# A change to a kernel

A Trainium2 kernel in Tile. Each change is traced through the code before it is run; then its result is given, and at the end why.

## The inputs

From the reference program:

~~~python
kernel_name = 'mk_decoder_preln_d1_seqx_r4_18aae9'
~~~

The reference program's inputs, by name, type and shape:

~~~text
x: float32 [4, 1024, 256]
ctx_1024: float32 [4, 77, 256]
mask_SxS2_ik0: int32 [1024, 77]
L0_attn_w_qkv: float32 [256, 768]
L0_attn_w_out: float32 [256, 256]
L0_xattn_Wq: float32 [256, 256]
L0_xattn_bq: float32 [256]
L0_xattn_Wk: float32 [256, 256]
L0_xattn_bk: float32 [256]
L0_xattn_Wv: float32 [256, 256]
L0_xattn_bv: float32 [256]
L0_xattn_Wo: float32 [256, 256]
L0_xattn_bo: float32 [256]
L0_ffn_clip_x: float32 [1]
L0_ffn_clip_down: float32 [1]
L0_ffn_w_gate: float32 [704, 256]
L0_ffn_w_up: float32 [704, 256]
L0_ffn_w_down: float32 [256, 704]
~~~

## The kernel

This version passes the check below. Parts that the changes do not touch are left out, as marked.

~~~python
from contextlib import ExitStack
import concourse.bass as bass
import concourse.tile as tile
from concourse import mybir
from concourse._compat import with_exitstack
from concourse.masks import make_identity
F32 = mybir.dt.float32
BF16 = mybir.dt.bfloat16
I32 = mybir.dt.int32
I8 = mybir.dt.int8
AF = mybir.ActivationFunctionType
ALU = mybir.AluOpType
AX = mybir.AxisListType
PSUM = bass.MemoryType.PSUM
P = 128
NEG = -1.0e30
QMAX = 127.0
EPS = 1e-5
@with_exitstack
def decoder_layer(
    ctx: ExitStack,
    tc: tile.TileContext,
# ... lines 23 to 41 left out
):
    nc = tc.nc
    B, S, D = x.shape
    SK = ctx_in.shape[1]
    FF = w_gate.shape[0]
    NT = S // P
    NC = D // P
    H, HD, SL = 16, 16, 32
    NP = 2
    NS = 2
    NJ = 4
    NH = 2
    HT = NT // NH
    HS = S // NH
    NF = (FF + P - 1) // P
    FR = [min(P, FF - i * P) for i in range(NF)]
    QSCALE = 1.0 / HD**0.5
    const = ctx.enter_context(tc.tile_pool(name="const", bufs=1))
    xpool = ctx.enter_context(tc.tile_pool(name="xpool", bufs=1))
    fw = ctx.enter_context(tc.tile_pool(name="fw", bufs=1))
    small = ctx.enter_context(tc.tile_pool(name="small", bufs=3))
    xb = [xpool.tile([P, NT, D], F32, name=f"x{b}", tag=f"x{b}") for b in range(B)]
    def load_x(b, hf):
        nc.sync.dma_start(
            out=xb[b][:, hf * HT : (hf + 1) * HT, :],
            in_=x[b, hf * HS : (hf + 1) * HS, :].rearrange("(t p) d -> p t d", p=P),
        )
    w_pool = ctx.enter_context(tc.tile_pool(name="w_pool", bufs=1))
    w_s = w_pool.tile([P, NC, 3 * D], F32, name="w_s")
    wo_s = w_pool.tile([P, NC, D], F32, name="wo_s")
# ... lines 72 to 77 left out
        for hf in range(NH):
            load_x(b, hf)
    ident = const.tile([P, P], F32, name="ident")
    make_identity(nc, ident)
    ident_bf = const.tile([P, P], BF16, name="ident_bf")
    nc.vector.tensor_copy(ident_bf, ident)
    nokey = const.tile([P, 1], F32, name="nokey")
    neghalf = const.tile([P, NT], F32, name="neghalf")
    nc.gpsimd.memset(neghalf, -0.5)
    sig = []
    for i, clip in enumerate((clip_x, clip_down)):
        sg = const.tile([P, 1], F32, name=f"sig{i}")
        nc.scalar.dma_start(out=sg, in_=clip.partition_broadcast(P))
        nc.scalar.activation(sg, sg, AF.Exp, scale=-1.0)
        sig.append(sg)
    def sigmoids():
        for sg in sig:
            nc.vector.tensor_scalar(sg, sg, 1.0, None, ALU.add)
            nc.vector.reciprocal(sg, sg)
    mv3 = const.tile([P, B, NT, 2], F32, name="mv3")
    rs3 = const.tile([P, B, NT], F32, name="rs3")
    xmax = const.tile([P, B * NT], F32, name="xmax")
    wgT = fw.tile([P, NC, FF], BF16, name="wgT")
    wuT = fw.tile([P, NC, FF], BF16, name="wuT")
    wdT = fw.tile([P, NF, D], BF16, name="wdT")
    gsc = fw.tile([P, NF], F32, name="gsc")
    usc = fw.tile([P, NF], F32, name="usc")
    dsc = fw.tile([P, NC], F32, name="dsc")
    dsc_row = fw.tile([P, D], F32, name="dsc_row")
    nc.gpsimd.memset(gsc, 0.0)
    nc.gpsimd.memset(usc, 0.0)
    def begin_rstd(mv):
        n = mv.shape[1]
        ve = small.tile([P, NT], F32, name="ve")[:, :n]
        nc.vector.tensor_scalar(ve, mv[:, :, 1], EPS, None, ALU.add)
        r0 = small.tile([P, NT], F32, name="r0")[:, :n]
        nc.gpsimd.tensor_tensor(r0, ve, neghalf[:, :n], ALU.pow)
        return ve, r0
    def end_rstd(begun, r):
        ve, r0 = begun
        n = ve.shape[1]
        a = small.tile([P, NT], F32, name="nra")[:, :n]
        nc.vector.tensor_tensor(a, r0, r0, ALU.mult)
        c = small.tile([P, NT], F32, name="nrc")[:, :n]
        nc.vector.scalar_tensor_tensor(c, a, -0.5, ve, ALU.mult, ALU.mult)
        nc.vector.scalar_tensor_tensor(r, c, 1.5, r0, ALU.add, ALU.mult)
    class Stats:
        def __init__(self, b, hf, mv, rs):
            self.b, self.t0 = b, hf * HT
            self.mv, self.rs = mv, rs
        def tiles(self, i0, i1, then=False):
            st = small.tile([P, HT, 6], F32, name="bnst")
            for i in range(i0, i1):
                nc.vector.bn_stats(st[:, i, :], xb[self.b][:, self.t0 + i, :])
            for i in range(i0, i1):
                nc.vector.bn_aggr(self.mv[:, i, :], st[:, i, :])
            if then:
                self.begun = begin_rstd(self.mv)
        def end(self):
            end_rstd(self.begun, self.rs)
    with ExitStack() as att:
        att.enter_context(tc.manual_schedule(engines=None))
        wp = att.enter_context(tc.tile_pool(name="wp", bufs=1))
        stage = att.enter_context(tc.tile_pool(name="stage", bufs=2))
        work = att.enter_context(tc.tile_pool(name="work", bufs=2))
        ps_b = att.enter_context(tc.tile_pool(name="ps_b", bufs=8, space=PSUM))
        def bank(name):
            return ps_b.tile([P, 512], F32, name=name, tag="b")
        rows, qrows, onerow = [], [], []
        for o in range(NS):
            m = wp.tile([P, 1], F32, name=f"rows{o}")
            w = wp.tile([P, 1], F32, name=f"onerow{o}")
            for dst, first, n in ((m, o * HD, HD), (w, (1 - o) * HD, 1)):
                at = stage.tile([P, NJ, HD], F32, name="at", tag="at", bufs=4)
# ... lines 152 to 160 left out
                )
                nc.vector.tensor_reduce(dst, at, AX.XY, ALU.max)
            q = wp.tile([P, 1], F32, name=f"qrows{o}")
            nc.vector.tensor_scalar(q, m, QSCALE, None, ALU.mult)
            rows.append(m)
            qrows.append(q)
            onerow.append(w)
        ones = wp.tile([1, P], F32, name="ones")
        nc.gpsimd.memset(ones, 1.0)
        f = stage.tile([P, 2, P], F32, name="cb_f", tag="stage")
# ... lines 171 to 180 left out
        cown = wp.tile([P, 2, P], BF16, name="cown")
        nc.vector.tensor_copy(cown, f)
        cboth = wp.tile([P, 2 * P], BF16, name="cboth")
        nc.vector.memset(cboth, 0.0)
        nc.vector.tensor_copy(cboth[:, P:], f[:, 0, :])
        def slot_of(v, h):
            return v.rearrange("p h e -> p (h e)")[:, h * (HD + 1) : h * (HD + 1) + SL]
        vtiles = []
        for i in range(5):
            t = wp.tile([P, 2, H + 1, HD + 1], F32, name=f"vt{i}")
            nc.gpsimd.memset(t, 1.0)
            vtiles.append(t)
        turn = {"v": 0}
        def next_of(key, tiles):
            turn[key] += 1
            return tiles[(turn[key] - 1) % len(tiles)]
        wq_s, wk_s, wv_s = (w_s[:, :, i * D : (i + 1) * D] for i in range(3))
        wq_x = wp.tile([P, NC, D], F32, name="wq_x")
        wo_x = wp.tile([P, NC, D], F32, name="wo_x")
        kx = wp.tile([P, NP, NS, B * SK], F32, name="kx")
        vx = wp.tile([SK, B, H + 1, HD + 1], F32, name="vx")
        mb_n = wp.tile([P, NT, SK], BF16, name="mb_n")
        mb_t = wp.tile([SK, S], BF16, name="mb_t")
        bq_p = wp.tile([P, NP, NS], F32, name="bq_p")
        bk_p = wp.tile([P, NP, NS], F32, name="bk_p")
        bv_r = wp.tile([1, D], F32, name="bv_r")
        bo_b = wp.tile([P, D], F32, name="bo_b")
        def prep_cross():
            wx, cT, raws = {}, [], {}
            def load_biases():
                with nc.allow_non_contiguous_dma(reason="256-element biases"):
                    for name, src in (("q", bq), ("k", bk)):
                        raws[name] = small.tile([P, NP], F32, name="raw_b")
                        nc.sync.dma_start(out=raws[name], in_=src.rearrange("(g p) -> p g", p=P))
                nc.sync.dma_start(out=bv_r, in_=bv.rearrange("(o d) -> o d", o=1))
                nc.sync.dma_start(out=bo_b, in_=bo.partition_broadcast(P))
            def biases():
                for name, dst, by, plus in (("q", bq_p, qrows, None), ("k", bk_p, rows, onerow)):
                    for o in range(NS):
                        nc.vector.tensor_scalar(dst[:, :, o], raws[name], by[o], None, ALU.mult)
                        if plus is not None:
                            nc.vector.tensor_scalar(
                                dst[:, :, o], dst[:, :, o], plus[o], None, ALU.add
                            )
            def transposed(w, name, dst=None):
                def load():
                    raws[name] = stage.tile([P, NC, D], F32, name="raw_w", tag="stage")
                    nc.sync.dma_start(out=raws[name], in_=w.rearrange("(c p) i -> p c i", p=P))
                def turn():
                    wx[name] = dst
                    if dst is None:
                        wx[name] = work.tile([P, NC, D], F32, name=name, tag="wkv", bufs=1)
                    for ic in range(NC):
# ... lines 234 to 240 left out
                        nc.vector.tensor_copy(wx[name][:, ic, :], ps[:, 0:D])
                return [load, turn]
            def load_context():
                raws["c"] = stage.tile([SK, B, D], F32, name="craw", tag="stage")
                nc.sync.dma_start(out=raws["c"], in_=ctx_in.rearrange("b k d -> k b d"))
            def context():
                for c in range(NC):
                    t = work.tile([P, B, SK], F32, name="cT", tag="cT", bufs=2)
                    ps = bank("ps_c")
                    for b in range(B):
                        nc.tensor.transpose(
                            ps[:, b * SK : (b + 1) * SK],
                            raws["c"][:, b, c * P : (c + 1) * P],
                            ident[:SK, :SK],
                        )
                    nc.vector.tensor_copy(t.rearrange("p b k -> p (b k)"), ps[:, : B * SK])
                    cT.append(t)
            def keys():
                for g in range(NP):
                    ps = bank("ps_kx")
                    for c in range(NC):
                        nc.tensor.matmul(
                            ps[:, : B * SK],
                            wx["wk_x"][:, c, g * P : (g + 1) * P],
                            cT[c].rearrange("p b k -> p (b k)"),
                            start=(c == 0),
                            stop=(c == NC - 1),
# ... lines 268 to 277 left out
            def vals(b0, clear=False):
                if clear:
                    nc.gpsimd.memset(vx, 1.0)
                for b in range(b0, b0 + 2):
                    ps = bank("ps_vx")
                    for c in range(NC):
                        nc.tensor.matmul(
                            ps[:SK, :D],
                            cT[c][:, b, :],
                            wx["wv_x"][:, c, :],
                            start=(c == 0),
# ... lines 289 to 294 left out
            def load_mask():
                raws["m"] = stage.tile([P, NT, SK], I32, name="mraw", tag="stage")
                nc.sync.dma_start(out=raws["m"], in_=mask.rearrange("(t p) k -> p t k", p=P))
            def mask_bias():
                nc.vector.tensor_scalar(mb_n, raws["m"], 0.0, NEG, ALU.is_equal, ALU.mult)
                best = small.tile([P, NT], F32, name="best")
                nc.vector.tensor_reduce(best, mb_n, AX.X, ALU.max)
                least = raws["l"] = small.tile([P, 1], F32, name="least")
                nc.vector.tensor_reduce(least, best, AX.X, ALU.min)
                nc.vector.tensor_scalar(least, least, -NEG, None, ALU.mult)
                nc.vector.tensor_tensor(least, least, least, ALU.subtract)
                raws["w"] = stage.tile([P, P], F32, name="allones", tag="stage")
                nc.gpsimd.memset(raws["w"], 1.0)
            def mask_T():
                ps = ps_b.tile([P, NT, P], BF16, name="ps_m", tag="b")
                for t in range(NT):
                    nc.tensor.transpose(ps[:SK, t, :], mb_n[:, t, :], ident_bf)
                nc.vector.tensor_copy(mb_t, ps[:SK].rearrange("p t q -> p (t q)"))
                ps = bank("ps_nk")
                nc.tensor.matmul(ps[:, 0:1], raws["w"], raws["l"], start=True, stop=True)
                nc.vector.tensor_copy(nokey, ps[:, 0:1])
# ... lines 316 to 326 left out
        def row_scale(raw, rows, scale_out):
            a = small.tile([P, 1], F32, name="wamax")
            nc.vector.tensor_reduce(a[:rows], raw, AX.X, ALU.max, apply_absolute_value=True)
            nc.vector.tensor_scalar(scale_out, a[:rows], 1.0 / QMAX, None, ALU.mult)
            inv = small.tile([P, 1], F32, name="winv")
            nc.vector.reciprocal(inv[:rows], scale_out)
            return inv
        def quantise_rows(raw, rows, inv, q):
            q8 = small.tile([P, FF], I8, name="w8", bufs=1)[:rows, : raw.shape[1]]
            nc.vector.tensor_scalar(q8, raw, inv[:rows], None, ALU.mult)
            nc.vector.tensor_copy(q, q8)
        def prep_ffn():
            def rows_of(w, dst, sc, f):
                n = FR[f]
                kept = {}
                def load():
                    kept["raw"] = stage.tile([P, D], F32, name="raw_f", tag="stage")
                    nc.sync.dma_start(out=kept["raw"][:n], in_=w[f * P : f * P + n, :])
                def scale():
                    kept["i"] = row_scale(kept["raw"][:n], n, sc[:n, f : f + 1])
                def quant():
                    kept["q"] = stage.tile([P, D], BF16, name="q_f", tag="stage_q")
                    quantise_rows(kept["raw"][:n], n, kept["i"], kept["q"][:n])
                def turn():
                    ps = ps_b.tile([P, NC, P], BF16, name="ps_f", tag="b")
                    for c in range(NC):
                        nc.tensor.transpose(
                            ps[:, c, :n], kept["q"][:n, c * P : (c + 1) * P], ident_bf[:n, :n]
                        )
                    nc.vector.tensor_copy(dst[:, :, f * P : f * P + n], ps[:, :, :n])
                return [load, scale, quant, turn]
            def down(c):
                kept = {}
                def load():
                    kept["raw"] = stage.tile([P, FF], F32, name="raw_d", tag="stage")
                    nc.sync.dma_start(out=kept["raw"], in_=w_down[c * P : (c + 1) * P, :])
                def scale():
                    kept["i"] = row_scale(kept["raw"], P, dsc[:, c : c + 1])
                def quant():
                    kept["q"] = stage.tile([P, FF], BF16, name="q_d", tag="stage_q")
                    quantise_rows(kept["raw"], P, kept["i"], kept["q"])
                    kept["w"] = stage.tile([P, P], F32, name="wide", tag="stage")
                    nc.vector.tensor_copy(kept["w"], dsc[:, c : c + 1].to_broadcast([P, P]))
                def turn():
                    ps = ps_b.tile([P, NF, P], BF16, name="ps_d", tag="b")
                    for f in range(NF):
                        n = FR[f]
                        nc.tensor.transpose(ps[:n, f, :], kept["q"][:, f * P : f * P + n], ident_bf)
                    full = FF // P
                    nc.vector.tensor_copy(
                        wdT[:, :full, c * P : (c + 1) * P], ps[:, :full, :]
                    )
                    if full < NF:
                        n = FR[-1]
                        nc.vector.tensor_copy(wdT[:n, full, c * P : (c + 1) * P], ps[:n, full, :])
                    ps = bank("ps_ds")
                    nc.tensor.transpose(ps[:, :P], kept["w"], ident)
                    nc.vector.tensor_copy(dsc_row[:, c * P : (c + 1) * P], ps[:, :P])
                return [load, scale, quant, turn]
            pieces = []
            for w, dst, sc in ((w_gate, wgT, gsc), (w_up, wuT, usc)):
                for f in range(NF):
                    pieces.append(rows_of(w, dst, sc, f))
            return pieces + [down(c) for c in range(NC)]
        class Job:
            def __init__(self, kind, b):
                self.kind, self.b = kind, b
                self.st = {}
                self.xn, self.xnT, self.vs, self.q, self.k = {}, {}, {}, {}, {}
                self.aN, self.aT, self.mx, self.pts, self.av = {}, {}, {}, {}, {}
        def stats_of(job, hf):
            mv = small.tile([P, HT, 2], F32, name="mv", bufs=6)
            rs = small.tile([P, HT], F32, name="rs", bufs=6)
            job.st[hf] = Stats(job.b, hf, mv, rs)
            return job.st[hf]
        def normed(job, hf, tiles):
            eng = nc.vector if job is jobs[0] else nc.gpsimd
            for i in tiles:
                t = hf * HT + i
                xn = work.tile([P, D], F32, name="xn", tag="xn", bufs=4)
                job.xn[hf, i] = xn
                eng.tensor_scalar(
                    xn,
                    xb[job.b][:, t, :],
                    job.st[hf].mv[:, i, 0:1],
                    job.st[hf].rs[:, i : i + 1],
                    ALU.subtract,
                    ALU.mult,
                )
        def normed_T(job, hf):
            xnT = work.tile([P, NC, HS], F32, name="xnT", tag="xnT", bufs=4)
# ... lines 418 to 428 left out
        def add_bias(job, hf):
            xs = xb[job.b][:, hf * HT : (hf + 1) * HT, :]
            nc.gpsimd.tensor_tensor(
                xs, xs, bo_b.unsqueeze(1).to_broadcast([P, HT, D]), ALU.add
            )
# ... lines 434 to 448 left out
        def project(job, g, which, hf):
            out = job.q if which == "q" else job.k
            w = wq_x if job.kind == "X" else (wq_s if which == "q" else wk_s)
            if hf == 0:
                for o in range(NS):
                    out[g, o] = work.tile([P, S], F32, name=which, tag="qk", bufs=8)
# ... lines 455 to 463 left out
            for o in range(NS):
                dst = out[g, o][:, hf * HS : (hf + 1) * HS]
                if job.kind == "X":
                    nc.scalar.activation(
                        dst, ps, AF.Identity, bias=bq_p[:, g, o : o + 1], scale=qrows[o]
                    )
                elif which == "q":
                    nc.scalar.activation(dst, ps, AF.Copy, scale=qrows[o])
                else:
                    nc.scalar.activation(dst, ps, AF.Identity, bias=onerow[o], scale=rows[o])
        def max_bias(job, g, o, u):
            if u == 0:
                job.mx[g, o] = work.tile([P, NJ, NT], F32, name="mx", tag="mx", bufs=3)
            job.nb = banks = [bank("sc_n") for _ in range(NJ)]
            for j in range(NJ):
                if job.kind == "S" and j % 2:
                    continue
                if job.kind == "S":
                    nc.tensor.matmul(
                        banks[j].rearrange("p (i a k) -> p i a k", i=2, a=2)[:, :, 1, :],
                        ident_bf,
                        cown,
                        start=True,
                        stop=True,
                        skip_group_check=True,
                    )
                else:
                    nc.tensor.matmul(
                        banks[j][:, : HT * SK],
                        ident_bf,
                        mb_n[:, u * HT : (u + 1) * HT, :].rearrange("p t k -> p (t k)"),
                        start=True,
                        stop=False,
                    )
        def maxima(job, g, o, u):
            q, mx, banks = job.q[g, o], job.mx[g, o], job.nb
            if job.kind == "S":
                k = job.k[g, o]
                for i in range(2):
                    t = 2 * u + i
                    k0 = max(t - 1, 0)
                    n = (t + 1 - k0) * P
                    for j in range(NJ):
                        r = slice(j * SL, (j + 1) * SL)
                        nc.tensor.matmul(
# ... lines 509 to 511 left out
                            start=j % 2 == 1,
                            stop=True,
                            skip_group_check=True,
                        )
                tiles = 2
            else:
                k = kx[:, g, o, job.b * SK : (job.b + 1) * SK]
                banks = [t[:, : HT * SK] for t in banks]
                for i in range(HT):
                    t = u * HT + i
                    for j in range(NJ):
                        r = slice(j * SL, (j + 1) * SL)
                        nc.tensor.matmul(
                            banks[j][:, i * SK : (i + 1) * SK],
                            q[r, t * P : (t + 1) * P],
                            k[r, :],
                            start=False,
                            stop=(i == HT - 1),
                        )
                tiles = HT
            for j in range(NJ):
                if job.kind == "S" and j % 2:
                    for i in range(2):
                        t = 2 * u + i
                        n = 2 * P if t else P
                        junk = work.tile([P, 2 * P], BF16, name="junk", tag="junk", bufs=1)
                        nc.vector.tensor_tensor_reduce(
                            out=junk[:, 2 * P - n :],
                            in0=banks[j][:, (i + 1) * 2 * P - n : (i + 1) * 2 * P],
                            in1=cboth[:, 2 * P - n :],
                            scale=-1.0,
                            scalar=-NEG,
                            op0=ALU.add,
                            op1=ALU.min,
                            accum_out=mx[:, j, t : t + 1],
                        )
                    continue
                if job.kind == "S" and u == 0:
                    parts = ((0, 1, banks[j][:, P : 2 * P]), (1, 2, banks[j][:, 2 * P :]))
                else:
                    parts = ((tiles * u, tiles * (u + 1), banks[j]),)
                for a, b, scores in parts:
                    nc.vector.tensor_reduce(
                        mx[:, j, a:b],
                        scores.rearrange("p (i k) -> p i k", i=b - a),
                        AX.X,
                        ALU.max,
                        negate=True,
                    )
        def put_maxima(job, g, o):
# ... lines 562 to 565 left out
            mxT = work.tile([NJ * NT, P], F32, name="mxT", tag="mxT", bufs=2)
# ... lines 567 to 573 left out
        def weight_bias(job, g, o, u):
            job.tb = banks = [bank("sc_t") for _ in range(NJ)]
            if job.kind == "X":
                s = slice(u * HS, (u + 1) * HS)
                for j in range(NJ):
                    nc.tensor.matmul(
                        banks[j][:SK], ident_bf[:SK, :SK], mb_t[:, s], start=True, stop=False
                    )
        def weights(job, g, o, u):
            q, banks = job.q[g, o], job.tb
            if job.kind == "S":
                k = job.k[g, o]
                w = 0
                for i in range(2):
                    t = 2 * u + i
                    n = min(2 * P, S - t * P)
                    for j in range(NJ):
                        r = slice(j * SL, (j + 1) * SL)
                        nc.tensor.matmul(
                            banks[j][:, w : w + n],
                            k[r, t * P : (t + 1) * P],
                            q[r, t * P : t * P + n],
                            start=True,
                            stop=True,
                        )
                    w += n
                for j in range(NJ):
                    pt = work.tile([P, 2, 2, P], F32, name="pt", tag="pt", bufs=16)
# ... lines 602 to 614 left out
            else:
                k = kx[:, g, o, job.b * SK : (job.b + 1) * SK]
                s = slice(u * HS, (u + 1) * HS)
                for j in range(NJ):
                    r = slice(j * SL, (j + 1) * SL)
                    nc.tensor.matmul(banks[j][:SK], k[r, :], q[r, s], start=False, stop=True)
                for j in range(NJ):
                    pt = work.tile([SK, HS], F32, name="ptx", tag="pt", bufs=16)
                    nc.scalar.activation(pt, banks[j][:SK], AF.Exp)
                    job.pts[g, o, j, u] = pt
        def weighted_values(job, g, o, hf):
            ps = bank("ps_av")
            heads = [2 * NJ * g + 2 * j + o for j in range(NJ)]
            if job.kind == "S":
                t0 = hf * HT
                for kb in range(max(t0 - 1, 0), t0 + HT):
                    a0, a1 = max(kb, t0), min(kb + 2, t0 + HT)
                    for j in range(NJ):
                        nc.tensor.matmul(
                            ps[j * SL : (j + 1) * SL, (a0 - t0) * P : (a1 - t0) * P],
                            slot_of(job.vs[kb // 2][:, kb % 2], heads[j]),
                            job.pts[g, o, j, kb // 2][:, kb % 2, a0 - kb : a1 - kb, :],
                            start=(kb == max(t0 - 1, 0)),
                            stop=True,
                            skip_group_check=True,
                        )
            else:
                for j in range(NJ):
                    nc.tensor.matmul(
                        ps[j * SL : (j + 1) * SL, :],
                        slot_of(vx[:, job.b], heads[j]),
                        job.pts[g, o, j, hf],
                        start=True,
                        stop=True,
                    )
            job.av[g, o, hf] = work.tile([P, HS], F32, name="o_sb", tag="o_sb", bufs=1)
            nc.vector.transpose(job.av[g, o, hf], ps)
        def normalise(job, g, o, hf, tail):
            if o == 0:
                job.aN[g, hf] = work.tile([P, HS], F32, name="aN", tag="aN", bufs=2)
            on = job.av[g, o, hf].rearrange("p (s e) -> p s e", e=SL)
            rec = small.tile([P, HS // SL, 1], F32, name="rec")
            nc.vector.reciprocal(rec, on[:, :, HD : HD + 1])
            aN = job.aN[g, hf].rearrange("p (s e) -> p s e", e=SL)
            (nc.gpsimd if tail else nc.vector).tensor_tensor(
                aN[:, :, o * HD : (o + 1) * HD],
                on[:, :, 0:HD],
# ... lines 662 to 664 left out
        def by_features(job, g, o, hf):
            if o == NS - 1:
                if g == 0:
                    job.aT[hf] = work.tile([P, NC, HS], F32, name="aT", tag="aT", bufs=3)
                nc.vector.transpose(job.aT[hf][:, g, :], job.aN[g, hf])
        def out_project(job, hf, t2):
# ... lines 671 to 684 left out
            nc.vector.tensor_tensor(xs, xs, ps, ALU.add)
        def third_max(b, hf, big):
            ts = slice(b * NT + hf * HT, b * NT + (hf + 1) * HT)
            nc.vector.tensor_tensor(
                xmax[:, ts], big, rs3[:, b, hf * HT : (hf + 1) * HT], ALU.mult
            )
        def third_norm(b, hf, slot):
            ts = slice(hf * HT, (hf + 1) * HT)
            st = Stats(b, hf, mv3[:, b, ts, :], rs3[:, b, ts])
            minus = small.tile([P, HT, 1], F32, name="minus")
            big = small.tile([P, HT], F32, name="big", bufs=4)
            far = {}
            def mean():
                nc.vector.tensor_scalar(minus, st.mv[:, :, 0:1], -1.0, None, ALU.mult)
            def spread(i0, i1):
                for i in range(i0, i1):
                    far[i] = work.tile([P, D], F32, name="far", tag="far", bufs=2)
                    nc.scalar.activation(
                        far[i], xb[b][:, hf * HT + i, :], AF.Abs, bias=minus[:, i, :]
                    )
            def largest(i0, i1):
                for i in range(i0, i1):
                    nc.vector.tensor_reduce(big[:, i : i + 1], far[i], AX.X, ALU.max)
            for i, (cost, fns) in enumerate(
                (
                    (1.1, [lambda: st.tiles(0, 2)]),
                    (1.2, [lambda: st.tiles(2, HT, True), mean]),
                    (0.2, [st.end, lambda: after.append(lambda: spread(0, 2))]),
                    (0.7, [lambda: largest(0, 2), lambda: after.append(lambda: spread(2, HT))]),
                    (0.8, [lambda: largest(2, HT), lambda: third_max(b, hf, big)]),
                )
            ):
                def piece(fns=fns):
                    for fn in fns:
                        fn()
                aside(slot + i, slot + i + 3, cost, piece)
        last_norm = {}
        def third_norm_of(b, hf, t2):
            i = hf * HT + 2 * t2
            if i == 0:
                last_norm["ve"] = small.tile([P, NT], F32, name="ve3", bufs=1)
                last_norm["r0"] = small.tile([P, NT], F32, name="r3", bufs=1)
                last_norm["ends"] = small.tile([P, 2, NT], F32, name="ends", bufs=1)
            ve, r0, ends = (last_norm[k] for k in ("ve", "r0", "ends"))
            st = small.tile([P, HT, 6], F32, name="bnst")
            for k in range(2):
                nc.vector.bn_stats(st[:, k, :], xb[b][:, i + k, :])
            for k in range(2):
                nc.vector.bn_aggr(mv3[:, b, i + k, :], st[:, k, :])
            if t2 == HT // 2 - 1:
                ts = slice(hf * HT, (hf + 1) * HT)
                nc.vector.tensor_scalar(ve[:, ts], mv3[:, b, ts, 1], EPS, None, ALU.add)
                nc.gpsimd.tensor_tensor(r0[:, ts], ve[:, ts], neghalf[:, :HT], ALU.pow)
            for which, op in enumerate((ALU.max, ALU.min)):
                nc.vector.tensor_reduce(
                    ends[:, which, i : i + 2], xb[b][:, i : i + 2, :], AX.X, op
                )
            if i == NT - 2:
                nc.vector.tensor_tensor(
                    ends,
                    ends,
                    mv3[:, b, :, 0].unsqueeze(1).to_broadcast([P, 2, NT]),
                    ALU.subtract,
                )
                big = small.tile([P, NT], F32, name="big8", bufs=1)
                nc.vector.scalar_tensor_tensor(
                    big, ends[:, 1, :], -1.0, ends[:, 0, :], ALU.mult, ALU.max
                )
                end_rstd((ve, r0), rs3[:, b, :])
                nc.vector.tensor_tensor(
                    xmax[:, b * NT : (b + 1) * NT], big, rs3[:, b, :], ALU.mult
                )
        jobs = [Job(k, int(b)) for k, b in ("S0", "S1", "S2", "X0", "S3", "X1", "X2", "X3")]
        units, starts = [], {}
        for job in jobs:
            for g in range(NP):
                for o in range(NS):
                    starts[job, g, o] = len(units)
                    n = NT // 2 if job.kind == "S" else NH
                    units += [(job, g, o, u) for u in range(n)]
        LEAD = 5
        N = len(units)
        first, last = -LEAD - 2, N + 8
        tasks = []
        beside = []
        values_of, added, puts, early, late = {}, {}, {}, {}, {}
        after = []
        def task(a, by, cost, fn, *args):
            tasks.append((a, by, len(tasks), cost, fn, args))
        def aside(a, by, cost, fn, *args):
            beside.append((a, by, len(beside), cost, fn, args))
        def next_in(queue, slot, spent, cap):
            ready = [t for t in queue if t[0] <= slot]
            if not ready:
                return None
            t = min(ready, key=lambda t: t[1:3])
            if t[1] > slot and spent and spent + t[3] > cap:
                return None
            queue.remove(t)
            return t
        def project_all(job, g, hf, *when):
            for which, (a, by) in zip(("q", "k") if job.kind == "S" else ("q",), when):
                task(a, by, 1.0, project, job, g, which, hf)
        for j, job in enumerate(jobs):
            S_ = job.kind == "S"
            t0 = starts[job, 0, 0]
            n0 = t0 - LEAD
            m = NT // 2 if S_ else NH
            sts = [stats_of(job, hf) for hf in range(NH)] if j == 0 else None
            if j == 0:
                for hf in range(NH):
                    sts[hf].tiles(0, HT, True)
                    sts[hf].end()
                    normed(job, hf, range(HT))
            for hf in range(NH):
                if j == 0:
                    task(first, first + hf, 0.6, normed_T, job, hf)
                    by = first + 1 + 2 * hf
                    project_all(job, 0, hf, (first, by), (first, by))
                else:
                    st = stats_of(job, hf)
                    there = first if S_ else added[job.b, hf] + 1
                    alone = t0 > starts[jobs[6], 0, 0]
                    if S_:
                        at = n0 - 12 + 5 * hf
                    elif alone:
                        at = max(n0 - 8 + 3 * hf, there)
                    else:
                        at = n0 - 12 + 5 * hf
                        if job is jobs[6]:
                            at = n0 - 11 + 4 * hf
                    assert at >= there
                    aside(at, at, 1.1, st.tiles, 0, 2)
                    aside(at + 1, at + 1, 1.2, st.tiles, 2, HT, True)
                    aside(at + 2, at + 2, 0.2, st.end)
                    if alone:
                        early.setdefault(at + 3, []).append((normed, (job, hf, range(HT))))
                        at += 4
                    else:
                        for i in range(2):
                            early.setdefault(at + 3 + i, []).append(
                                (normed, (job, hf, (2 * i, 2 * i + 1)))
                            )
                        at += 6
                    task(at, at, 0.6, normed_T, job, hf)
                    if not S_:
                        late.setdefault(at, []).append((add_bias, (job, hf)))
                    if S_:
                        by = n0 - 2 + 3 * hf
                        project_all(job, 0, hf, (max(at, t0 - 8), by), (max(at, t0 - 8), by + 1))
                    else:
                        project_all(job, 0, hf, (at, n0 - 1 + hf))
                g = NP - 1
                n = starts[job, g, 0] - LEAD
                if S_:
                    a = t0 if j else first
# ... lines 841 to 843 left out
            for g in range(NP):
                for o in range(NS):
                    tau = starts[job, g, o]
                    puts.setdefault(tau + m - LEAD, []).append((job, g, o))
                    for hf in range(NH):
                        at = tau + (hf + 1) * m // NH + 1
                        values_of.setdefault(at, []).append((job, g, o, hf))
            if S_:
                for t2 in range(NT // 2):
                    a, by = ((-3, -1), (-1, 1), (3, 3), (4, 4))[t2]
                    task(t0 + a, t0 + by, 1.0, values, job, t2)
            then = jobs[j + 1].kind if j + 1 < len(jobs) else ""
            for hf in range(NH):
                end = tau + (hf + 1) * m // NH + 2
                for t2 in range(HT // 2):
                    if S_ and then == "S":
                        by = end + 5 + 2 * t2 + hf
                    elif S_ and job.b < B - 1:
                        by = end + 2 + 2 * t2
                    elif then == "S":
                        by = end + 4 + t2 + hf
                    else:
                        by = end + t2 + (then == "X")
                    task(end, by, 1.0, out_project, job, hf, t2)
                added[job.b, hf] = by
        x0 = starts[jobs[3], 0, 0] - LEAD
        aside(4, 6, 0.3, sigmoids)
        for i, piece in enumerate(prep_cross()):
            at = 5 + 3 * i
            for k, fn in enumerate(piece):
                task(at + k, at + k, 0.3, fn)
        for i, (load, scale, quant, put) in enumerate(prep_ffn()):
            at = starts[jobs[2], 0, 0] - 1 + 4 * i
            aside(at, at, 0.0, load)
            aside(at + 1, at + 2, 1.0, scale)
            aside(at + 3, at + 4, 1.0, quant)
            task(at + 5, at + 6, 0.2, put)
        for slot in range(first, last):
            now = units[slot] if 0 <= slot < N else None
            ahead = units[slot + LEAD] if 0 <= slot + LEAD < N else None
            for fn, args in early.get(slot, ()):
                fn(*args)
            tail = slot >= N - LEAD
            for args in values_of.get(slot, ()):
                weighted_values(*args)
                normalise(*args, tail)
                if not tail or slot > N:
                    by_features(*args)
            spent = 0.0
            cap = 1.35 if now and ahead else 2.3
            while t := next_in(tasks, slot, spent, cap):
                spent += t[3]
                fn, args = t[4:]
                fn(*args)
                if fn is out_project:
                    job, hf, t2 = args
                    if job.kind == "X":
                        if slot >= N:
                            third_norm_of(job.b, hf, t2)
                        elif t2 == HT // 2 - 1:
                            third_norm(job.b, hf, slot)
            spent = 0.0
            while t := next_in(beside, slot, spent, 1.2):
                spent += t[3]
                t[4](*t[5])
            if tail and slot <= N:
                for args in values_of.get(slot, ()):
                    by_features(*args)
            for args in puts.get(slot, ()):
                put_maxima(*args)
            if ahead:
                max_bias(*ahead)
                if now and now[0].kind == "X":
                    weight_bias(*now)
                maxima(*ahead)
            if now:
                if not (ahead and now[0].kind == "X"):
                    weight_bias(*now)
                weights(*now)
            for fn, args in late.get(slot, ()):
                fn(*args)
            while after:
                after.pop(0)()
        assert not tasks and not beside, (tasks, beside)
    with ExitStack() as ffn:
        ffn.enter_context(tc.manual_schedule(engines=None))
        fp = ffn.enter_context(tc.tile_pool(name="fp", bufs=1))
        gate = ffn.enter_context(ExitStack())
        fwk = gate.enter_context(tc.tile_pool(name="fwk", bufs=3))
        ps_f = ffn.enter_context(tc.tile_pool(name="ps_f", bufs=8, space=PSUM))
        warm = small.tile([P, 1], F32, name="warm")
        nc.scalar.activation(warm, mv3[:, B - 1, NT - 1, 0:1], AF.Silu)
        def act_scale(maxima, sg, name):
            col = small.tile([P, 1], F32, name="gcol")
            nc.vector.tensor_reduce(col, maxima, AX.X, ALU.max)
            wide = fp.tile([P, P], F32, name=f"gwide_{name}")
            nc.vector.tensor_copy(wide, col.to_broadcast([P, P]))
            ps = ps_f.tile([P, P], F32, name="ps_gm", tag="b")
            nc.tensor.transpose(ps, wide, ident)
            top = small.tile([P, 1], F32, name="gtop")
            nc.vector.tensor_reduce(top, ps, AX.X, ALU.max)
            scale = fp.tile([P, 1], F32, name=f"s_{name}")
            nc.vector.tensor_scalar(scale, top, sg, 1.0 / QMAX, ALU.mult, ALU.mult)
            inv = fp.tile([P, 1], F32, name=f"i_{name}")
            nc.vector.reciprocal(inv, scale)
            return scale, inv
        sx, ix = act_scale(xmax, sig[0], "x")
        ax = fp.tile([P, B, NT], F32, name="ax")
        nc.vector.tensor_scalar(ax, rs3, ix, None, ALU.mult)
        cx = fp.tile([P, B, NT], F32, name="cx")
        nc.vector.scalar_tensor_tensor(cx, mv3[:, :, :, 0], -1.0, ax, ALU.mult, ALU.mult)
        hT = fp.tile([P, NF, B * S], F32, name="hT")
        NB = B * S // HS
        hmax = fp.tile([P, NB - 1 + NF // 2], F32, name="hmax")
        class Input:
            def __init__(self, n):
                self.b, self.hf = divmod(n, NH)
                self.v = fwk.tile([P, HT, D], I8, name="v")
                self.q = fwk.tile([P, HT, D], BF16, name="xq")
            def quantise(self, i0, i1, eng=None):
                for i in range(i0, i1):
                    t = self.hf * HT + i
                    a, c = ax[:, self.b, t : t + 1], cx[:, self.b, t : t + 1]
                    v, src = self.v[:, i, :], xb[self.b][:, t, :]
                    if eng is None:
                        nc.scalar.activation(v, src, AF.Identity, bias=c, scale=a)
                    else:
                        eng.tensor_scalar(v, src, a, c, ALU.mult, ALU.add)
            def widen(self, i0, i1, eng):
                eng.tensor_copy(self.q[:, i0:i1, :], self.v[:, i0:i1, :])
            def turn(self, i0, i1):
                if not hasattr(self, "ps"):
                    self.ps = ps_f.tile([P, NC, HS], BF16, name="ps_x", tag="b")
                for i in range(i0, i1):
                    for c in range(NC):
                        nc.tensor.transpose(
                            self.ps[:, c, i * P : (i + 1) * P],
                            self.q[:, i, c * P : (c + 1) * P],
                            ident_bf,
                        )
            def take(self):
                self.T = fwk.tile([P, NC, HS], BF16, name="xqT")
                nc.scalar.copy(self.T, self.ps)
        def gate_up(n, xqT, steps):
            s = slice(n * HS, (n + 1) * HS)
            for f in range(NF):
                r = FR[f]
                fs = slice(f * P, f * P + r)
                pg = ps_f.tile([P, HS], F32, name="pg", tag="b")
                pu = ps_f.tile([P, HS], F32, name="pu", tag="b")
# ... lines 994 to 998 left out
                act = fwk.tile([P, HS], F32, name="act", bufs=5)
                nc.scalar.activation(act[:r], pg[:r], AF.Silu, scale=gsc[:r, f : f + 1])
                nc.vector.scalar_tensor_tensor(
                    hT[:r, f, s], pu[:r], usc[:r, f : f + 1], act[:r], ALU.mult, ALU.mult
                )
                if n == NB - 1 and f % 2:
                    nc.vector.tensor_reduce(
                        hmax[:, n + f // 2 : n + f // 2 + 1],
                        hT[:, f - 1 : f + 1, s],
                        AX.XY,
                        ALU.max,
                        apply_absolute_value=True,
                    )
                for step in steps.get(f, ()):
                    step()
            if n < NB - 1:
                nc.vector.tensor_reduce(
                    hmax[:, n : n + 1], hT[:, :, s], AX.XY, ALU.max, apply_absolute_value=True
                )
        def rows_out(t0):
            b, t = divmod(t0, NT)
            return out[b, t * P : (t + 2) * P, :].rearrange("(t p) d -> p t d", p=P)
        for t0 in range(0, B * NT - 4, 4):
            nc.sync.dma_start(out=rows_out(t0), in_=xb[t0 // NT][:, t0 % NT : t0 % NT + 2, :])
# ... lines 1023 to 1033 left out
        for n in range(NB):
# ... lines 1035 to 1037 left out
            def at(f, fn, *args):
                steps.setdefault(f, []).append(lambda: fn(*args))
            if n == 0:
                at(0, ins[1].quantise, 2, HT)
                at(1, ins[1].widen, 0, HT, nc.gpsimd)
            if n + 2 < NB:
                ins.append(Input(n + 2))
                at(2, ins[n + 2].quantise, 0, 2)
                at(3, ins[n + 2].quantise, 2, HT)
# ... lines 1047 to 1052 left out
        fwk = ffn.enter_context(tc.tile_pool(name="fwd", bufs=2))
        sh, ih = act_scale(hmax, sig[1], "h")
        def quantised_h(t0, nt, step):
            q8 = fwk.tile([P, NF, nt * P], I8, name="h8", tag=f"h8{nt}", bufs=2)
            q = fwk.tile([P, NF, nt * P], BF16, name="hq", tag=f"hq{nt}", bufs=2)
            for i in range(0, nt, step):
                s = slice(i * P, (i + step) * P)
                nc.scalar.activation(
                    q8[:, :, s],
                    hT[:, :, (t0 + i) * P : (t0 + i + step) * P],
                    AF.Copy,
                    scale=ih,
                )
                nc.vector.tensor_copy(q[:, :, s], q8[:, :, s])
            return q
        def down(q, t0, nt):
            for t2 in range(nt // 2):
                po = ps_f.tile([P, 2, D], F32, name="po", tag="b")
# ... lines 1071 to 1082 left out
                y = fwk.tile([P, 2, D], F32, name="y", bufs=6)
# ... lines 1084 to 1101 left out
_INS = [
# ... lines 1103 to 1121 left out
_OUTS = [((4, 1024, 256), "float32")]
def kernel(**inputs):
# ... lines 1124 to 1130 left out
    for name in _INS:
        a = _np.ascontiguousarray(inputs[name])
        arrays[f"in_{name}_dram"] = a
        args.append(
            nc.dram_tensor(
# ... lines 1136 to 1138 left out
    for i, (shape, dtype) in enumerate(_OUTS):
        dt = _mybir.dt.from_np(_np.dtype(dtype))
        args.append(nc.dram_tensor(f"out_{i}_dram", shape, dt, kind="ExternalOutput").ap())
# ... lines 1142 to 1146 left out
~~~

## The check

Each version is built for the chip and then run in the instruction-level simulator with its race detector on. The run must end, and the outputs must be finite and agree with the reference within bounds. A version can fail by a data race, a semaphore race, a deadlock, NaN or inf, wrong values, a read of memory that it has not written, or a refusal by the build. The simulator fills memory that was never written with NaN and refuses most reads of bytes that still belong to an earlier tile. Tile gives a tile its slot at its first write; tiles of one tag take their slots in the order in which the code first writes them, while other ready work may be reordered; a deadlock over slots is found when the kernel is built.

## Change 1, to the kernel above

~~~diff
--- before.py
+++ after.py
@@ -108,9 +108,9 @@
     nc.gpsimd.memset(usc, 0.0)
     def begin_rstd(mv):
         n = mv.shape[1]
-        ve = small.tile([P, NT], F32, name="ve")[:, :n]
+        ve = small.tile([P, NT], F32, name="ve", bufs=4)[:, :n]
         nc.vector.tensor_scalar(ve, mv[:, :, 1], EPS, None, ALU.add)
-        r0 = small.tile([P, NT], F32, name="r0")[:, :n]
+        r0 = small.tile([P, NT], F32, name="r0", bufs=4)[:, :n]
         nc.gpsimd.tensor_tensor(r0, ve, neghalf[:, :n], ALU.pow)
         return ve, r0
     def end_rstd(begun, r):
@@ -705,19 +705,22 @@
             def largest(i0, i1):
                 for i in range(i0, i1):
                     nc.vector.tensor_reduce(big[:, i : i + 1], far[i], AX.X, ALU.max)
-            for i, (cost, fns) in enumerate(
-                (
-                    (1.1, [lambda: st.tiles(0, 2)]),
-                    (1.2, [lambda: st.tiles(2, HT, True), mean]),
-                    (0.2, [st.end, lambda: after.append(lambda: spread(0, 2))]),
-                    (0.7, [lambda: largest(0, 2), lambda: after.append(lambda: spread(2, HT))]),
-                    (0.8, [lambda: largest(2, HT), lambda: third_max(b, hf, big)]),
-                )
-            ):
-                def piece(fns=fns):
+            pieces = (
+                (1.1, [lambda: st.tiles(0, 2)]),
+                (1.2, [lambda: st.tiles(2, HT, True), mean]),
+                (0.2, [st.end, lambda: after.append(lambda: spread(0, 2))]),
+                (0.7, [lambda: largest(0, 2), lambda: after.append(lambda: spread(2, HT))]),
+                (0.8, [lambda: largest(2, HT), lambda: third_max(b, hf, big)]),
+            )
+            def launch(i, slot):
+                cost, fns = pieces[i]
+                def piece():
                     for fn in fns:
                         fn()
-                aside(slot + i, slot + i + 3, cost, piece)
+                    if i + 1 < len(pieces):
+                        launch(i + 1, present["slot"] + 1)
+                aside(slot, slot + (6 if b < B - 2 else 2), cost, piece)
+            launch(0, slot)
         last_norm = {}
         def third_norm_of(b, hf, t2):
             i = hf * HT + 2 * t2
@@ -768,6 +771,7 @@
         tasks = []
         beside = []
         values_of, added, puts, early, late = {}, {}, {}, {}, {}
+        present = {}
         after = []
         def task(a, by, cost, fn, *args):
             tasks.append((a, by, len(tasks), cost, fn, args))
@@ -809,10 +813,10 @@
                         at = n0 - 12 + 5 * hf
                     elif alone:
                         at = max(n0 - 8 + 3 * hf, there)
+                    elif job is jobs[6]:
+                        at = n0 - 11 + 4 * hf
                     else:
                         at = n0 - 12 + 5 * hf
-                        if job is jobs[6]:
-                            at = n0 - 11 + 4 * hf
                     assert at >= there
                     aside(at, at, 1.1, st.tiles, 0, 2)
                     aside(at + 1, at + 1, 1.2, st.tiles, 2, HT, True)
@@ -866,7 +870,6 @@
                         by = end + t2 + (then == "X")
                     task(end, by, 1.0, out_project, job, hf, t2)
                 added[job.b, hf] = by
-        x0 = starts[jobs[3], 0, 0] - LEAD
         aside(4, 6, 0.3, sigmoids)
         for i, piece in enumerate(prep_cross()):
             at = 5 + 3 * i
@@ -875,10 +878,11 @@
         for i, (load, scale, quant, put) in enumerate(prep_ffn()):
             at = starts[jobs[2], 0, 0] - 1 + 4 * i
             aside(at, at, 0.0, load)
-            aside(at + 1, at + 2, 1.0, scale)
-            aside(at + 3, at + 4, 1.0, quant)
-            task(at + 5, at + 6, 0.2, put)
+            aside(at + 1, at + 3, 1.0, scale)
+            aside(at + 3, at + 5, 1.0, quant)
+            task(at + 6, at + 7, 0.2, put)
         for slot in range(first, last):
+            present["slot"] = slot
             now = units[slot] if 0 <= slot < N else None
             ahead = units[slot + LEAD] if 0 <= slot + LEAD < N else None
             for fn, args in early.get(slot, ()):
@@ -903,7 +907,7 @@
                         elif t2 == HT // 2 - 1:
                             third_norm(job.b, hf, slot)
             spent = 0.0
-            while t := next_in(beside, slot, spent, 1.2):
+            while t := next_in(beside, slot, spent, 2.4 if tail else 1.2):
                 spent += t[3]
                 t[4](*t[5])
             if tail and slot <= N:
~~~

### Trace

**1. Hunks.**
- `begin_rstd`: tags `ve` and `r0` in `small` go from 3 to 4 slots.
- `third_norm`: five `aside` entries with fixed windows become a chain. Piece i+1 is queued at `present["slot"] + 1` when piece i runs, with a window of 6 (b < 2) or 2. Tags touched include `minus` (3), `big` (4), `far` (2), `ve`, `r0`.
- `present = {}` is added and set at the top of each slot.
- The `elif job is jobs[6]` branch is reordered, and the unused `x0` is removed.
- `prep_ffn`: scale is due +3, quant +5, put +6 to +7. Tags: `stage`, `stage_q`, `winv`.
- The `beside` cap is 2.4 in the tail.

**2. Small hunks.** `alone` holds only for t0 > `starts[jobs[6],0,0]`, so it is never true for jobs[6], and the branch order gives the same `at`. `present["slot"]` is set before any `piece` runs. Two extra slots of [128, 8] F32 are tiny. All instructions and operands are the old ones, so operand legality is unchanged.

**3. prep_ffn slots.** Does a `stage` tile outlive its two slots? Piece i loads at a and piece i+2 at a+8, while quant i is forced by a+5. For `down`, `wide` is first written after `quantise_rows` has read `raw_d`. It is read by `turn`, forced by a+7, and in slot a+7 the tasks run before `beside`, hence before the next `wide`. Scale precedes quant at a+3 by its earlier deadline. At a+6 the put follows a quant due at a+5. The prep_cross list is left out, so its overlap with slot 31 onward is not judged. The rest closes.

**4. Unit starts.** S jobs have 16 units, X jobs 8: S0 0, S1 16, S2 32, X0 48, S3 56, X1 72, X2 80, X3 88, N = 96. X0 `tau` is 54, so its half-0 second `out_project` is due 62 and half-1's is due 64. X1: `tau` 78, due 83 and 84. Call the chains A (X0 h0), B (X0 h1), C (X1 h0) and D (X1 h1). `far` has `bufs=2`, and each `spread` takes two tiles, released only by the matching `largest`.

**5. Beside queue by hand.** FF is `w_gate.shape[0]`, 704 in the input list. With NF = 6, FFN loads fall at 31+4i up to 83. Forced stats: X1 at 60–62, X2 at 64–66 and 68–70, X3 at 75–77 and 78–80. The cap is 1.2. A starts about 62, B about 64.
- 62–66: stats, scales and quants fill every slot.
- 67: A p0 (due 68, 62+6). 70: B p0 forced.
- 71 quant, 72 A p1 (due 74), 73 scale, 74 quant, 75–76 stats.
- 77: B p1 forced. 78–79: stats, scale.
- 79: A p2 forced; `spread(0,2)` of A at slot end.
- 81: scale 1.0, then B p2 at 0.2 fits; `spread(0,2)` of B at slot end.
- 82: quant 1.0. 83: A p3 (due 86); `spread(2,HT)` of A at slot end.
- 84: scale. 85: B p3 (due 88); `spread(2,HT)` of B at slot end.
- 86: quant 1.0 (due 88). 87: C p0, due at most 89, cost 1.1.
- A p4 became ready at 84 and is due 90, so it runs at 88 at the earliest.

**6. Are the `far` slots then enough?** First writes go A0 A1, B0 B1, A2 A3, B2 B3. B0 B1 wait for A p3, two slots later in the code. A2 A3 take the slots freed by B p3 at 85. B2 B3, written by ScalarE at the end of 85, need A2 A3 released. Their reader is `largest(2, HT)` of A, on VectorE at slot 88.

In the old version the windows were fixed at slot+i+3. With starts 62 and 64, A p4 was due 69, and B p2 was due 69, with its spread at slot end. A had finished reading before B's first spread.

**7. Does that wait close a cycle?** `manual_schedule(engines=None)` is taken to keep the written order on each engine, and the Trainium skill's page on PSUM says ScalarE and VectorE queues are strict FIFO.
- ScalarE is held at B's `spread(2,HT)`, end of slot 85.
- Slot 86 `weights` for X2 puts `nc.scalar.activation(pt, banks[j][:SK], AF.Exp)` behind it. Those exps fill `job.pts` and free four `sc_t` banks.
- Slot 87, X kind: `max_bias` takes four banks and `weight_bias` four more, before `maxima`. `ps_b` has 8 slots, so some of these need the slot-86 `sc_t` banks. TensorE stops, and the slot-87 maxima on VectorE wait.
- Independently, slot 88 runs `weighted_values` for the unit whose weights were written in slot 86 (tau + 2). Its `nc.vector.transpose(job.av..., ps)` precedes `beside` in slot 88.
- A's `largest(2, HT)` comes after both on VectorE, and it alone frees `far`.

The cycle is ScalarE spread B → `far` slot → VectorE largest A → VectorE maxima or transpose → TensorE → ScalarE exps → spread B. It uses printed lines only, apart from parts of `maxima` whose reduction is printed.

**8. How firm are the slot numbers?** If A starts at 61, p0 is forced at 67, yet p1 still lands at 72 and p2 at 79. If B starts at 63, its p1 moves to 74 and p2 still fits only at about 81. C p0 (due ≤ 89) always sorts before A p4 (due 90).

**9. Other tags.** `minus` has three slots and only A and B hold it until about 85; C p1 comes at 88 or later. `ve`/`r0`: A at 72, X3 at 76, B at 77, X3 at 79, so four slots suffice even in ring order.

**10. End of range.** X2's chains start by 92. In the tail two pieces cost at most 2.4 and both fit, so the chains alone pose no evident threat to `assert not tasks and not beside`.

**11. Weighing.** Values are unchanged, since the same instructions merely move. The one serious finding is `far` with two slots, shared by chains A and B that now interleave with several slots between spread and largest. That gives a slot deadlock, found by the build. Doubt remains over the left-out task windows, and whether ScalarE work may be moved past the waiting spread. The forecast is deadlock.

Verdict before the run: it deadlocks (chance of passing: 30 in 100).

### Result

The version deadlocked.

~~~text
DeadlockException: Deadlock detected!
Tile far_7054 (needed by I-7055, InstActivation from kernel.py::702) is waiting for a slot of tag 'far' (without tag= or offset=, a tile's tag is its name) of pool 'work' (bufs=2); all of that tag's slots are held by far_6879, far_6881.
Tile sc_t_7099 (needed by I-7103, InstMatmult from kernel.py::579) is waiting for a slot of tag 'b' of pool 'ps_b' (bufs=8); all of that tag's slots are held by ps_t_7076, sc_n_7088, sc_n_7089, sc_n_7090, sc_n_7091, sc_t_7096, sc_t_7097, sc_t_7098.
If the tiles on a line above must be live at the same time, raise bufs= for their tag or give some of them another tag.
  line 1146, in kernel: with _tile.TileContext(nc) as tc:
~~~

## Trying a fix

Steps 6 and 7 found the cycle. `far_7054` is a `spread` activation waiting because `far_6879` and `far_6881` fill both slots, their `largest` still unwritten; `sc_t_7099` is the PSUM leg, with eight banks held. One repair is to write outstanding reads before another `spread`.

~~~diff
--- before.py
+++ after.py
@@ -692,10 +692,12 @@
             ts = slice(hf * HT, (hf + 1) * HT)
             st = Stats(b, hf, mv3[:, b, ts, :], rs3[:, b, ts])
-            minus = small.tile([P, HT, 1], F32, name="minus")
-            big = small.tile([P, HT], F32, name="big", bufs=4)
+            minus = small.tile([P, HT, 1], F32, name="minus", bufs=6)
+            big = small.tile([P, HT], F32, name="big", bufs=6)
             far = {}
             def mean():
                 nc.vector.tensor_scalar(minus, st.mv[:, :, 0:1], -1.0, None, ALU.mult)
             def spread(i0, i1):
+                while unread:
+                    unread.pop(0)()
                 for i in range(i0, i1):
                     far[i] = work.tile([P, D], F32, name="far", tag="far", bufs=2)
@@ -703,7 +705,9 @@
                         far[i], xb[b][:, hf * HT + i, :], AF.Abs, bias=minus[:, i, :]
                     )
+                unread.append(lambda: largest(i0, i1))
             def largest(i0, i1):
                 for i in range(i0, i1):
-                    nc.vector.tensor_reduce(big[:, i : i + 1], far[i], AX.X, ALU.max)
+                    if i in far:
+                        nc.vector.tensor_reduce(big[:, i : i + 1], far.pop(i), AX.X, ALU.max)
             pieces = (
                 (1.1, [lambda: st.tiles(0, 2)]),
@@ -773,4 +777,5 @@
         values_of, added, puts, early, late = {}, {}, {}, {}, {}
         present = {}
+        unread = []
         after = []
         def task(a, by, cost, fn, *args):
~~~

Every `spread` now follows the reads of the previous pair in the code, so two `far` slots suffice without more large tiles. A `largest` already written becomes a no-op. Six `minus` and six `big` slots cover all six `third_norm` chains; three `minus` slots could block VectorE when four chains overlap in the tail. Their growth is a few dozen bytes per partition. Slot order in left-out lines remains the main doubt, so passing is likely but not certain. Chance of passing: 83 in 100.

The patched version was refused by the build.

~~~text
ValueError: Not enough space for pool "work" with 110.3125 kb per partition, max_allocated=0 in MemoryType.SB. There was 110.15625 kb per partition left
  Pool allocated at kernel.py:142
  line 1152, in kernel: decoder_layer(tc, *args)
~~~

### A second try, on top of the first

The build stopped at allocation, so the first try leaves the deadlock cure untested; its patch fell short on space. Pool `work` needs 110.3125 KiB and 110.15625 KiB are left: 160 bytes short per partition. The first patch added three `minus` and two `big` slots to `small`; at 32 bytes each, the padded size, that is exactly 160, so change 1 had left no room. `small` has `bufs=3` by default, but the printed code makes `best`, `least` and `warm` only once each: `mask_bias` is likely queued once, and `warm` stands outside any loop. Two idle slots in each of three tags are 192 bytes. Giving them back pays for the six-slot tags, which keep all chains from reusing a `minus` or `big` slot.

~~~diff
--- before.py
+++ after.py
@@ -298,7 +298,7 @@
             def mask_bias():
                 nc.vector.tensor_scalar(mb_n, raws["m"], 0.0, NEG, ALU.is_equal, ALU.mult)
-                best = small.tile([P, NT], F32, name="best")
+                best = small.tile([P, NT], F32, name="best", bufs=1)
                 nc.vector.tensor_reduce(best, mb_n, AX.X, ALU.max)
-                least = raws["l"] = small.tile([P, 1], F32, name="least")
+                least = raws["l"] = small.tile([P, 1], F32, name="least", bufs=1)
                 nc.vector.tensor_reduce(least, best, AX.X, ALU.min)
                 nc.vector.tensor_scalar(least, least, -NEG, None, ALU.mult)
@@ -941,5 +941,5 @@
         fwk = gate.enter_context(tc.tile_pool(name="fwk", bufs=3))
         ps_f = ffn.enter_context(tc.tile_pool(name="ps_f", bufs=8, space=PSUM))
-        warm = small.tile([P, 1], F32, name="warm")
+        warm = small.tile([P, 1], F32, name="warm", bufs=1)
         nc.scalar.activation(warm, mv3[:, B - 1, NT - 1, 0:1], AF.Silu)
         def act_scale(maxima, sg, name):
~~~

The three tags give back 192 bytes against a deficit of 160, so `work` should fit with 32 bytes over. Each tile is made once, so one slot loses nothing. The space refusal hid the deadlock check: the `unread` reads now have to prove themselves, and with two `far` slots each pair is read before the next is written. A further tag shortage from the moved pieces remains possible. Chance of passing: 83 in 100.

The patched version passed the check.

The run confirms that the patched version fits and ends without the slot deadlock; it was not run on a chip. The patch cures the fault. Where chains overlap, `largest` moves forward, giving up its distance from `spread`. The six `minus` and `big` slots are unproven, as no run tested them alone. The first try's "a few dozen bytes" was 160. That `mask_bias` is queued once is a guess at left-out lines. Alternatively, `launch` could hold back the next chain.

## Why change 1 failed

Two rules decide: by the check's text a tile gets its slot at its first write, and tiles of one tag are first written in code order; and `manual_schedule(engines=None)` keeps the written order on each engine, so a later read that would free a slot cannot be moved ahead of the work written before it on its engine. A write whose slot is freed only by later code can therefore close a cycle. Before the change, `slot + i + 3` fixed the windows when a chain was made; equal deadlines then ran by index. Pools share SBUF, so slots added to `small` shrink what `work` finds.

On a chip. The build stops while the instructions are being ordered, so no program exists and nothing reaches a chip.

The trace in hindsight. The forecast was right. Step 6 decided it: two `far` slots, chains interleaved by the sliding windows.

The reported bank wait is not step 7's "some of these need the slot-86 `sc_t` banks": the holders are one ps_t, four sc_n and three sc_t of the same call as sc_t_7099, with no earlier sc_t among them. The eighth bank was lost to ps_t, from left-out code. The read that frees ps_t is not printed either, so how that leg leads back to the waiting spread is inferred, and step 7's "It uses printed lines only" does not hold for the reported bank wait.

Which spread blocked is not settled. By step 5's own slots, B's first spread (81) already precedes A's `largest` (83). Step 7 took it that ScalarE work keeps its order. The result shows that the waiting spread was not overtaken in a way that saved the build. The patched version's pass agrees with step 6.

To carry over. When a change can move the pieces of chains that share a tag, for instance by counting each deadline from the last piece run, interleave two chains by hand. For each write that reuses a slot, find the last use that frees the slot. If that use is written later in the code, check that nothing it waits for waits in turn on the write.
